# A change to a kernel

A Trainium2 kernel in raw Bass. Each change is traced through the code before it is run; then its result is given, and at the end why.

## The kernel

This version passes the check below. Parts that the changes do not touch are left out, as marked.

~~~python
import math
from contextlib import ExitStack
import numpy as np
import concourse.bass as bass
from concourse import mybir
F32 = mybir.dt.float32
F32R = mybir.dt.float32r
I32 = mybir.dt.int32
ALU = mybir.AluOpType
ACT = mybir.ActivationFunctionType
AX = mybir.AxisListType
P = 128
N_NODES, D = 6250, 512
N_EDGES = 100000
KC = D // P
NT = -(-N_NODES // P)
NP = NT * P
WINDOW_ROWS = NP + P
TJ = 4
GE = TJ * P
NG = -(-N_EDGES // GE)
MUL = 128
# ... lines 23 to 28 left out
AW = D + 1
NW = NG // 2
B_SLOTS, B_LAG = 4, 4
D_SLOTS, D_LAG = 4, 7
# ... lines 33 to 36 left out
GP = NG // 2
def gnn_kernel(nc, x, src_g, dst_rows, dst_cols, attr_cols, feat_g, w_self, w_neigh, b_self, gamma, beta,
               alpha, w_up0, w_up1, w_mlp1, w_mlp2, w_mlp3, w_mlp4, w_out0, w_out1, out):
    table0 = nc.dram_tensor("table0", (NP, D), F32, kind="Internal").ap()
    table1 = nc.dram_tensor("table1", (NP, D), F32, kind="Internal").ap()
    resid = nc.dram_tensor("resid", (NP, D), F32, kind="Internal").ap()
    acc0 = nc.dram_tensor("acc0", (WINDOW_ROWS, AW), F32, kind="Internal").ap()
    meta = nc.dram_tensor("meta", (2, NG), I32, kind="Internal").ap()
    with ExitStack() as ctx:
        def sb(name, shape, dt=F32):
            return ctx.enter_context(nc.sbuf_tensor(name, shape, dt))
        def sem(name):
            return ctx.enter_context(nc.semaphore(name))
        def carve(arena, sizes):
            views, at = [], 0
            for shape in sizes:
                n = math.prod(shape)
                v = arena[:, at:at + n]
                if len(shape) == 2:
                    v = v.rearrange("p (a b) -> p a b", a=shape[0])
                if len(shape) == 3:
                    v = v.rearrange("p (a b c) -> p a b c", a=shape[0], b=shape[1])
                views.append(v)
                at += n
            assert at <= arena.shape[1], (at, arena.shape)
            return views
        big = sb("big", [P, NT * D])
        sel = sb("sel", [P, 4, TJ * P], F32R)
# ... lines 65 to 71 stand in the diff
        eps_t = sb("eps_t", [P, 1])
        ident = sb("ident", [P, P])
        iota_n = sb("iota_n", [P, P])
        window_start = sb("window_start", [P, NT])
        rel = sb("rel", [P, NG * TJ])
# ... lines 77 to 83 stand in the diff
        rstd = sb("rstd", [P, 2, 1])
        shift = sb("shift", [P, 2, 1])
        stats2 = sb("stats2", [P, 2, 6])
        mean_var2 = sb("mean_var2", [P, 2, 2])
        std2 = sb("std2", [P, 2, 1])
        rstd2 = sb("rstd2", [P, 2, 1])
        shift2 = sb("shift2", [P, 2, 1])
# ... lines 91 to 105 stand in the diff
                  (1, HALF), (1, HALF), (2, HALF), (1, 8 * MUL), (1, 8 * MUL), (2, 4 * MUL),
                  (1, NG * TJ * 4), (1, P), (1, P), (1, P), (1, D), (4, MUL)])
        prod = prod_u[:, :, 0:8 * MUL]
        def u_of(b):
# ... lines 110 to 127 stand in the diff
        s_pool_const = sem("s_pool_constants")
        s_meta_made = sem("s_meta_made")
        s_meta_out = sem("s_meta_out")
        s_meta_in = sem("s_meta_in")
        s_setup = sem("s_setup_chain")
        s_zero = sem("s_zero_rows")
        s_zeroed = sem("s_zero_tile")
        ENGINES = 5
        def barrier(eng, n):
            eng.drain().then_inc(s_bar, 1)
            eng.wait_ge(s_bar, ENGINES * n)
        def hold(eng):
            eng.sem_inc(s_held, 1)
        class Chain:
            def __init__(self, eng, s, base=0):
                self.eng, self.s, self.base, self.n = eng, s, base, 0
            def link(self, ins):
# ... lines 145 to 152 stand in the diff
        a_std = sem("a_std")
        a_shift = sem("a_shift")
        a_h = sem("a_h_ready")
        a_T = sem("a_h_transposed")
        a_Tc = sem("a_h_transposed_copied")
        a_mm = sem("a_products")
# ... lines 159 to 167 stand in the diff
                self.idx_in = [sem(f"{name}_idx_in{s}") for s in range(slots)]
# ... lines 169 to 171 left out
                self.lo = sem(f"{name}_lo")
# ... lines 173 to 179 left out
        bx = EdgeSemsB("bx", 1)
# ... lines 181 to 198 stand in the diff
                self.bufs = min(2, slots)
# ... lines 200 to 222 left out
        dx = EdgeSemsD("dx", 1)
# ... lines 224 to 232 stand in the diff
                        with eng.Fori(0, n_more) as w:
# ... lines 234 to 236 left out
        block = ctx.enter_context(nc.Block())
# ... lines 238 to 267 stand in the diff
                sp.dma_start(src_idx[s][:, :], src_g[bass.ds(g, 1), :, :].rearrange("a p j -> (a p) j")
# ... lines 269 to 272 left out
                    idx_b(bm, k, i, s, k)
# ... lines 274 to 288 stand in the diff
            sp.dma_start(w2_sb[:, 0, :], w_mlp2).then_inc(s_dw, 16)
# ... lines 290 to 306 left out
        def _(pool):
            nc.gpsimd.memset(ident[:, :], 0.0).then_inc(s_pool_const, 1)
            nc.gpsimd.memset(ones[:, :].bitcast(F32), 1.0)
            nc.gpsimd.memset(eps_t[:, :], LN_EPS)
            nc.gpsimd.iota(iota_n[:, :], pattern=[[1, P]], base=0, channel_multiplier=0,
# ... lines 312 to 341 stand in the diff
                pool.wait_ge(rows_free, (k + 1) * per_step)
                hold(pool)
            def gather_tile(x_, table, s, j):
                nc.gpsimd.indirect_dma_start(
                    rows[s][:, j * D:(j + 1) * D], None, table,
                    bass.IndirectOffsetOnAxis(ap=src_idx[s][:, j:j + 1], axis=0)).then_inc(x_.rows_in[s], 16)
# ... lines 348 to 374 left out
            def step_b(i, s):
                k = i * B_SLOTS + s
                known = isinstance(k, int)
                if s % 2 == 0 and not (known and k < B_LAG):
                    add_window(bm, acc0, stage_b, k - B_LAG, s // 2, i * 2 + s // 2 - B_LAG // 2,
                               first=known and k == B_LAG)
# ... lines 381 to 388 left out
            def general_b(x_, g, w, k):
                gather_waits(x_, k, 0, k, x_.summed, 1)
                for j in range(TJ):
                    gather_tile(x_, table0, 0, j)
# ... lines 393 to 437 stand in the diff
            pool.sem_inc(dm.lo_p, RING)
# ... lines 439 to 472 left out
            general_pass(pool, dx, general_d)
# ... lines 474 to 504 stand in the diff
            def b_hi(x_, i, s, k):
# ... lines 506 to 516 left out
            def b_round(i, last=False):
                for s in range(B_SLOTS):
                    k = i * B_SLOTS + s
                    if s == 1:
                        act.wait_ge(b_kept, i + 1)
                        nc.scalar.activation(hT_b[:, 0, :], big[:, bass.ds(i * D, D)], ACT.Copy).then_inc(b_hT, 1)
# ... lines 523 to 533 left out
            def general_b(x_, g, w, k):
                b_hi(x_, k, 0, k)
# ... lines 536 to 584 stand in the diff
            act.sem_inc(dm.sum_copied, 1)
# ... lines 586 to 591 left out
            def silu(x_, n, k, s):
                act.wait_ge(x_.layer[n], k + 1)
                to = (h1[:, 0, :], h2[:, 0, :], h3[:, s, :])[n]
                nc.scalar.activation(to, psum[:, 0, 0:HALF], ACT.Silu, scale=scales[n]).then_inc(x_.act[n], 1)
            def copy_sum(x_, k, w):
                act.wait_ge(x_.tile, k * TJ + TJ + RING)
                act.wait_ge(x_.T, w + 1)
                nc.scalar.activation(sum_sb[:, 0, :], flat[:, 3 * D:5 * D], ACT.Copy).then_inc(x_.sum_copied, 1)
# ... lines 600 to 622 left out
                def has(step):
                    return known is None or 0 <= known + step < NG
# ... lines 625 to 664 left out
            general_pass(act, dx, general_d)
# ... lines 666 to 690 stand in the diff
                                               ALU.subtract))
            full, part = divmod(N_EDGES, P)
# ... lines 693 to 728 stand in the diff
                                        iota_n[:, :].unsqueeze(1).to_broadcast([P, TJ, P]),
# ... lines 730 to 738 left out
            def b_lo(x_, s, k):
                for j in range(TJ):
                    dve.wait_ge(x_.hi, k * TJ + j + 1)
                    b = (s % x_.bufs) * TJ + j
                    nc.vector.tensor_tensor(lo_b[:, b, :], rows[s][:, j * D:(j + 1) * D],
                                            hi_b[:, b, :].bitcast(F32), ALU.subtract).then_inc(x_.lo, 1)
            dve.sem_inc(b_kept, 1)
            with dve.Fori(0, NT) as i:
                for s in range(B_SLOTS):
# ... lines 748 to 751 left out
                    if s == 2:
                        dve.wait_ge(b_self_mm, i + 1)
                        nc.vector.tensor_tensor(self_part[:, bass.ds(i * D, D)], psum[:, 4, :], bias_bc[:, :],
                                                ALU.add).then_inc(b_kept, 1)
            barrier(dve, 2)
            def general_b(x_, g, w, k):
                dve.wait_ge(x_.summed, k + 1)
                select(x_, rel_of_window(x_, g, w, k), 0)
# ... lines 760 to 818 stand in the diff
            nc.vector.tensor_scalar(w4_sb[:, 0, 0:3 * MUL], w4_sb[:, 0, 0:3 * MUL], silu_scale, None, ALU.mult)
            nc.vector.tensor_scalar(w4_sb[:, 0, 3 * MUL:], w4_sb[:, 0, 3 * MUL:], silu_scale / math.sqrt(3.0),
                                    None, ALU.mult)
            nc.vector.tensor_scalar(wout_sb[:, :, :], wout_sb[:, :, :], (2 * MUL) ** -0.5 / AVG_NEIGHBORS,
                                    None, ALU.mult).then_inc(s_dw_scaled, 1)
# ... lines 824 to 826 left out
            def products(x_, g, s, k, j):
# ... lines 828 to 830 left out
                s0, s1 = row[:, 0:MUL], row[:, MUL:]
# ... lines 832 to 885 left out
# ... lines 886 to 909 stand in the diff
            def b_step(x_, s, k, bank, w, parts, first=True, last=True):
# ... lines 911 to 913 left out
                for j in range(TJ):
                    sel_j = sel[:, s, j * P:(j + 1) * P]
                    pe.wait_ge(x_.lo, k * TJ + j + 1)
# ... lines 917 to 922 left out
            def self_product(i):
                pe.wait_ge(b_hT, i + 1)
                for c in range(KC):
                    last = nc.tensor.matmul(psum[:, 4, :], hT_b[:, 0, c * P:(c + 1) * P], ws_sb[:, c, :],
                                            start=(c == 0), stop=(c == KC - 1))
                last.then_inc(b_self_mm, 1)
# ... lines 929 to 933 left out
# ... lines 934 to 957 stand in the diff
# ... lines 958 to 962 left out
            def mlp(x_, n, i, s, k):
# ... lines 964 to 970 left out
                nc.tensor.matmul(psum[:, 0, 0:HALF], w, h, start=True, stop=True).then_inc(x_.layer[n], 1)
# ... lines 972 to 1013 left out
                def has(step):
                    return known is None or 0 <= known + step < NG
# ... lines 1016 to 1095 left out
~~~

## The check

Each version is built for the chip and then run in the instruction-level simulator with its race detector on. The run must end, and the outputs must be finite and agree with the reference within bounds. A version can fail by a data race, a semaphore race, a deadlock, NaN or inf, wrong values, a read of memory that it has not written, or a refusal by the build. The simulator fills memory that was never written with NaN and refuses most reads of bytes that still belong to an earlier tile.

## Change 1, to the kernel above

~~~diff
--- before.py
+++ after.py
@@ -65,7 +65,7 @@
         hi = sb("hi", [P, RING, 8 * MUL], F32R)
         lo = sb("lo", [P, RING, 8 * MUL], F32R)
         ones = sb("ones", [P, 2], F32R)
-        work = sb("work", [P, 2 * KC * D + 10 * D])
+        work = sb("work", [P, KC * D + D + 2 * AW + 2 * TJ * D])
         self_part = big
         bias_bc, gamma_bc, beta_bc = sb("bias_bc", [P, D]), sb("gamma_bc", [P, D]), sb("beta_bc", [P, D])
         alpha_bc = sb("alpha_bc", [P, 1])
@@ -77,7 +77,8 @@
         rel_w = sb("rel_w", [P, TJ])
         src_idx = [sb(f"src_idx{s}", [P, TJ], I32) for s in range(B_SLOTS)]
         meta_row = sb("meta_row", [1, 4 * NG], I32)
-        START, MORE, BEFORE = 0, NG, 2 * NG
+        START, MORE, BEFORE, TOTAL = 0, NG, 2 * NG, 3 * NG
+        FIRST, SPAN = 3 * NG + 1, 3 * NG + 2
         stats = sb("stats", [P, 2, 6])
         mean_var = sb("mean_var", [P, 2, 2])
         std = sb("std", [P, 2, 1])
@@ -91,15 +92,19 @@
         deg = sb("deg", [P, 2, 1])
         rdeg = sb("rdeg", [P, 2, 1])
         w_up = sb("w_up", [P, 2, MUL])
-        ws_sb, wn_sb, xt, ht, h_t, hn_t, res_t = carve(
-            work, [(KC, D), (KC, D), (2, D), (2, D), (2, D), (2, D), (2, D)])
+        ws_sb, wn_sb, xt, ht, h_t = carve(work, [(KC, D), (KC, D), (2, D), (2, D), (2, D)])
         _, hT_b, stage_b, rows_in_work = carve(work, [(KC, D), (1, D), (2, AW), (2, TJ * D)])
         rows_alone = sb("rows_alone", [P, B_SLOTS - 2, TJ * D])
+        hn_t, res_t, dst_r, dst_c, start_c = carve(
+            rows_alone[:, :, :].rearrange("p a b -> p (a b)"), [(2, D), (2, D), (2 * GE,), (NG * TJ,), (NG,)])
+        dst_r_i, dst_c_i, start_bc = dst_r[0:GP, :].bitcast(I32), dst_c.bitcast(I32), start_c.bitcast(I32)
+        up_t = rows_alone[:, 0, 0:2 * D].rearrange("p (a b) -> p a b", a=2)
+        zero = lo[:, 0, 0:AW].bitcast(F32)
         rows = [rows_alone[:, 0, :], rows_alone[:, 1, :], rows_in_work[:, 0, :], rows_in_work[:, 1, :]]
         hi_b = hi[:, :, :].rearrange("p a (b n) -> p (a b) n", b=2)
         lo_b = lo[:, :, :].rearrange("p a (b n) -> p (a b) n", b=2)
-        acc_t, res_c, h0_t, y_t, neg_t, x2_t, h2_t, h2T_t, up_t = carve(
-            work, [(2, AW), (2, D), (2, D), (2, D), (1, D), (2, D), (2, D), (1, D), (2, D)])
+        acc_t, res_c, h0_t, y_t, neg_t, x2_t, h2_t, h2T_t = carve(
+            work, [(2, AW), (2, D), (2, D), (2, D), (1, D), (2, D), (2, D), (1, D)])
         (prod_u, q_t, feat_t, h1, h2, h3, sum_sb, sumT_sb, o_sb, attr, w1_sb, w2_sb, w3_sb, w4_sb,
          wout_sb) = carve(
             big, [(RING, 9 * MUL), (RING, 3 * MUL), (D_SLOTS, HALF),
@@ -110,18 +115,19 @@
             return prod_u[:, b, 8 * MUL:]
         def p1_u(b):
             return prod_u[:, b, :].rearrange("p (c v) -> p c v", v=MUL)[:, 0::8, :]
-        _, dst_r, dst_c, start_c = carve(big, [(AW,), (2 * GE,), (NG * TJ,), (NG,)])
-        dst_r_i, dst_c_i, start_bc = dst_r[0:GP, :].bitcast(I32), dst_c.bitcast(I32), start_c.bitcast(I32)
-        least_g, most_g = sb("least_g", [GP, 2], I32), sb("most_g", [GP, 2], I32)
+        least_g = sb("least_g", [GP, 2], I32)
         least = sb("least", [GP, 2], I32)
         more = sb("more", [GP, 2], I32)
         more_f = sb("more_f", [1, NG])
         zero_f = sb("zero_f", [1, NG])
         prefix_f = sb("prefix_f", [1, NG])
+        from_start, from_end = sb("from_start", [1, NG]), sb("from_end", [1, NG])
+        bound_f = sb("bound_f", [1, 2])
         psum = ctx.enter_context(nc.psum_tensor("psum", [P, 8, D], F32))
         flat = psum[:, :, :].rearrange("p b n -> p (b n)")
         s_bar = sem("s_barrier")
         s_held = sem("s_waits_held")
+        s_wn = sem("s_w_neigh_in")
         s_w = sem("s_weights_in")
         s_dst = sem("s_dst_in")
         s_const = sem("s_constants_made")
@@ -145,8 +151,17 @@
                 self.n += 1
                 ins.then_inc(self.s, 1)
                 self.eng.wait_ge(self.s, self.base + self.n)
-        def pair(r, s):
-            return r * 2 + s
+        def rounds(eng, step, last):
+            peel = 5
+            for n in range(peel):
+                step(n, n % 2, n // 2)
+            with eng.Fori(peel // 2, NT // 2) as r:
+                step(2 * r + 1, 1, r)
+                step(2 * r + 2, 0, r + 1)
+            for n in range(NT, last):
+                step(n, n % 2, n // 2)
+        def has(n, back=0, least=0):
+            return not isinstance(n, int) or (0 <= n - back < NT and n >= least)
         a_x_in = [sem(f"a_x_in{s}") for s in range(2)]
         a_chain = sem("a_vector_chain")
         a_var = sem("a_variance")
@@ -159,9 +174,8 @@
         a_hn = sem("a_neigh_copied")
         a_kept = sem("a_transposed_kept")
         a_res = sem("a_resid_made")
-        a_res_out = sem("a_resid_out")
-        a_hn_out = sem("a_table_out")
-        a_out_free = sem("a_stored")
+        a_res_out = [sem(f"a_resid_out{s}") for s in range(2)]
+        a_hn_out = [sem(f"a_table_out{s}") for s in range(2)]
         class EdgeSemsB:
             def __init__(self, name, slots):
                 self.slots = slots
@@ -181,18 +195,17 @@
         b_hT = sem("b_hT_taken")
         b_self_mm = sem("b_self_product")
         b_kept = sem("b_self_kept")
-        c_in = [sem(f"c_in{s}") for s in range(2)]
-        c_chain = sem("c_vector_chain")
+        c_acc_in = [sem(f"c_acc_in{s}") for s in range(2)]
+        c_res_in = [sem(f"c_resid_in{s}") for s in range(2)]
+        c_chain_in, c_chain_out = sem("c_vector_chain_in"), sem("c_vector_chain_out")
         c_var, c_std, c_shift, c_y = sem("c_var"), sem("c_std"), sem("c_shift"), sem("c_y")
+        c_affine = sem("c_affine")
         c_var2, c_std2, c_shift2 = sem("c_var2"), sem("c_std2"), sem("c_shift2")
-        c_x2 = sem("c_x2_made")
-        c_h2 = sem("c_h2_made")
+        c_x2, c_h2 = sem("c_x2_made"), sem("c_h2_made")
         c_T, c_Tc, c_up = sem("c_h2_transposed"), sem("c_h2_transposed_copied"), sem("c_up_products")
         c_upc = sem("c_up_copied")
-        c_affine = sem("c_affine")
-        c_x2_out, c_up_out = sem("c_x2_out"), sem("c_table_out")
-        c_x2_free = sem("c_x2_stored")
-        c_up_free = sem("c_up_stored")
+        c_x2_out = [sem(f"c_x2_out{s}") for s in range(2)]
+        c_up_out = [sem(f"c_table_out{s}") for s in range(2)]
         class EdgeSemsD:
             def __init__(self, name, slots):
                 self.slots = slots
@@ -224,9 +237,12 @@
         s_dw = sem("d_weights_in")
         s_dw_scaled = sem("d_weights_scaled")
         def general_pass(eng, x, step):
-            any_more = eng.value_load(meta_row[0:1, 3 * NG:3 * NG + 1], min_val=0, max_val=NG * NT)
+            any_more = eng.value_load(meta_row[0:1, TOTAL:TOTAL + 1], min_val=0, max_val=NG * NT)
             with eng.If(any_more > 0):
-                with eng.Fori(0, NG) as g:
+                first = eng.value_load(meta_row[0:1, FIRST:FIRST + 1], min_val=0, max_val=NG - 1)
+                span = eng.value_load(meta_row[0:1, SPAN:SPAN + 1], min_val=1, max_val=NG)
+                with eng.Fori(0, span) as n:
+                    g = nc.s_assert_within(first + n, 0, NG - 1)
                     n_more = eng.value_load(meta_row[0:1, bass.ds(g + MORE, 1)], min_val=0, max_val=NT - 1)
                     before = eng.value_load(meta_row[0:1, bass.ds(g + BEFORE, 1)], min_val=0, max_val=NG * NT)
                     with eng.If(n_more > 0):
@@ -238,30 +254,41 @@
         @block.sync
         def _(sp):
             sp.dma_start(dst_r_i[:, :], dst_rows).then_inc(s_dst, 16)
-            sp.dma_start(dst_c_i[:, :], dst_cols).then_inc(s_dst, 16)
-            sp.dma_start(wn_sb, w_neigh.rearrange("(c p) n -> p c n", p=P)).then_inc(s_w, 16)
-            sp.dma_start(ws_sb, w_self.rearrange("(c p) n -> p c n", p=P)).then_inc(s_w, 16)
-            sp.dma_start(bias_bc[:, :], b_self).then_inc(s_w, 16)
-            sp.dma_start(gamma_bc[:, :], gamma).then_inc(s_w, 16)
-            sp.dma_start(beta_bc[:, :], beta).then_inc(s_w, 16)
-            sp.dma_start(alpha_bc[:, :], alpha).then_inc(s_w, 16)
-            sp.dma_start(w_up[:, 0, :], w_up0).then_inc(s_w, 16)
-            sp.dma_start(w_up[:, 1, :], w_up1).then_inc(s_w, 16)
-            def load_x(i, s):
-                t = pair(i, s)
-                sp.wait_ge(a_res, t + 1)
-                sp.dma_start(xt[:, s, :], x[bass.ds(t * P, P), :]).then_inc(a_x_in[s], 16)
-            sp.wait_ge(s_meta_made, 1)
-            sp.dma_start(meta[0, :].rearrange("(p c) -> p c", c=2), least[:, :]).then_inc(s_meta_out, 16)
-            sp.dma_start(meta[1, :].rearrange("(p c) -> p c", c=2), more[:, :]).then_inc(s_meta_out, 16)
-            sp.wait_ge(s_meta_out, 32)
-            sp.dma_start(meta_row[0:1, 0:2 * NG], meta.rearrange("(a r) g -> a (r g)", a=1)).then_inc(s_meta_in, 16)
-            sp.dma_start(start_bc[:, :], meta[0, :].partition_broadcast(P)).then_inc(s_meta_in, 16)
-            with sp.Fori(0, NT // 2) as i:
-                for s in range(2):
-                    load_x(i, s)
-            load_x(NT // 2, 0)
-            sp.wait_ge(s_zeroed, 1)
+            def move_a(n, s, r):
+                if has(n, 2):
+                    sp.wait_ge(a_res, n - 1)
+                if has(n):
+                    sp.dma_start(xt[:, s, :], x[bass.ds(n * P, P), :]).then_inc(a_x_in[s], 16)
+                if has(n, 2):
+                    sp.dma_start(resid[bass.ds((n - 2) * P, P), :], res_t[:, s, :]).then_inc(a_res_out[s], 16)
+                if has(n, 4):
+                    sp.wait_ge(a_hn, n - 3)
+                    sp.dma_start(table0[bass.ds((n - 4) * P, P), :], hn_t[:, s, :]).then_inc(a_hn_out[s], 16)
+                if isinstance(n, int) and n == 1:
+                    sp.dma_start(wn_sb, w_neigh.rearrange("(c p) n -> p c n", p=P)).then_inc(s_wn, 16)
+                    sp.dma_start(dst_c_i[:, :], dst_cols).then_inc(s_dst, 16)
+                    load_rest()
+            def load_rest():
+                sp.wait_ge(s_meta_made, 1)
+                sp.dma_start(meta[0, :].rearrange("(p c) -> p c", c=2), least[:, :]).then_inc(s_meta_out, 16)
+                sp.dma_start(meta[1, :].rearrange("(p c) -> p c", c=2), more[:, :]).then_inc(s_meta_out, 16)
+                sp.dma_start(bias_bc[:, :], b_self).then_inc(s_w, 16)
+                sp.dma_start(gamma_bc[:, :], gamma).then_inc(s_w, 16)
+                sp.dma_start(beta_bc[:, :], beta).then_inc(s_w, 16)
+                sp.dma_start(alpha_bc[:, :], alpha).then_inc(s_w, 16)
+                sp.dma_start(w_up[:, 0, :], w_up0).then_inc(s_w, 16)
+                sp.dma_start(w_up[:, 1, :], w_up1).then_inc(s_w, 16)
+                sp.dma_start(ws_sb, w_self.rearrange("(c p) n -> p c n", p=P)).then_inc(s_w, 16)
+                sp.wait_ge(s_meta_out, 32)
+                sp.dma_start(meta_row[0:1, 0:2 * NG], meta.rearrange("(a r) g -> a (r g)", a=1)
+                             ).then_inc(s_meta_in, 16)
+                sp.dma_start(start_bc[:, :], meta[0, :].partition_broadcast(P)).then_inc(s_meta_in, 16)
+            def landed(out_sems):
+                sp.wait_ge(out_sems[0], (NT + 1) // 2 * 16)
+                sp.wait_ge(out_sems[1], NT // 2 * 16)
+            rounds(sp, move_a, NT + 4)
+            landed(a_res_out)
+            landed(a_hn_out)
             barrier(sp, 1)
             def idx_b(x_, g, i, s, k):
                 sp.wait_ge(x_.summed, k + 1)
@@ -274,15 +301,23 @@
             barrier(sp, 2)
             general_pass(sp, bx, lambda x_, g, w, k: idx_b(x_, g, k, 0, k))
             barrier(sp, 3)
-            def load_c(i, s):
-                t = pair(i, s)
-                sp.wait_ge(c_x2, t + 1)
-                sp.dma_start(acc_t[:, s, :], acc0[bass.ds(t * P, P), :]).then_inc(c_in[s], 16)
-                sp.dma_start(res_c[:, s, :], resid[bass.ds(t * P, P), :]).then_inc(c_in[s], 16)
-            with sp.Fori(0, NT // 2) as i:
-                for s in range(2):
-                    load_c(i, s)
-            load_c(NT // 2, 0)
+            def move_c(n, s, r):
+                if has(n):
+                    if has(n, 2):
+                        sp.wait_ge(c_var, n - 1)
+                    sp.dma_start(acc_t[:, s, :], acc0[bass.ds(n * P, P), :]).then_inc(c_acc_in[s], 16)
+                if has(n, 4):
+                    sp.wait_ge(c_x2, n - 3)
+                if has(n, 2):
+                    sp.dma_start(res_c[:, s, :], resid[bass.ds((n - 2) * P, P), :]).then_inc(c_res_in[s], 16)
+                if has(n, 4):
+                    sp.dma_start(out[bass.ds((n - 4) * P, P), :], x2_t[:, s, :]).then_inc(c_x2_out[s], 16)
+                if has(n, 5):
+                    sp.wait_ge(c_upc, n - 4)
+                    sp.dma_start(table1[bass.ds((n - 5) * P, P), :], up_t[:, 1 - s, :]).then_inc(c_up_out[1 - s], 16)
+            rounds(sp, move_c, NT + 5)
+            landed(c_x2_out)
+            landed(c_up_out)
             barrier(sp, 4)
             sp.dma_start(attr[:, 0, :], attr_cols).then_inc(s_dw, 16)
             sp.dma_start(w1_sb[0:2 * BASIS, 0, :], w_mlp1).then_inc(s_dw, 16)
@@ -312,30 +347,18 @@
                            allow_small_or_imprecise_dtypes=True)
             nc.gpsimd.iota(window_start[:, :], pattern=[[P, NT]], base=0, channel_multiplier=0,
                            allow_small_or_imprecise_dtypes=True)
+            nc.gpsimd.iota(from_start[:, :], pattern=[[1, NG]], base=1, channel_multiplier=0,
+                           allow_small_or_imprecise_dtypes=True)
+            nc.gpsimd.iota(from_end[:, :], pattern=[[-1, NG]], base=NG, channel_multiplier=0,
+                           allow_small_or_imprecise_dtypes=True)
             pool.wait_ge(s_pool_const, 1)
             nc.gpsimd.affine_select(out=ident[:, :], in_=ident[:, :], compare_op=ALU.not_equal, fill=1.0,
                                     base=0, pattern=[[-1, P]], channel_multiplier=1).then_inc(s_const, 1)
             pool.wait_ge(s_zeroed, 1)
             with pool.Fori(0, WINDOW_ROWS // P) as t:
-                pool.dma_start(acc0[bass.ds(t * P, P), :], big[:, 0:AW]).then_inc(s_zero, 16)
-            pool.dma_start(out[NP:WINDOW_ROWS, :], big[:, 0:D]).then_inc(s_zero, 16)
+                pool.dma_start(acc0[bass.ds(t * P, P), :], zero).then_inc(s_zero, 16)
+            pool.dma_start(out[NP:WINDOW_ROWS, :], zero[:, 0:D]).then_inc(s_zero, 16)
             pool.wait_ge(s_zero, 16 * (WINDOW_ROWS // P + 1))
-            pool.sem_inc(a_out_free, 2)
-            def store_a(i, s):
-                t = pair(i, s)
-                pool.wait_ge(a_res, t + 3)
-                hold(pool)
-                pool.dma_start(resid[bass.ds(t * P, P), :], res_t[:, s, :]).then_inc(a_res_out, 16)
-                pool.wait_ge(a_hn, t + 3)
-                hold(pool)
-                pool.dma_start(table0[bass.ds(t * P, P), :], hn_t[:, s, :]).then_inc(a_hn_out, 16)
-                pool.wait_ge(a_res_out, t * 16 + 16)
-                pool.wait_ge(a_hn_out, t * 16 + 16)
-                pool.sem_inc(a_out_free, 1)
-            with pool.Fori(0, NT // 2) as i:
-                for s in range(2):
-                    store_a(i, s)
-            store_a(NT // 2, 0)
             barrier(pool, 1)
             def gather_waits(x_, i, s, k, rows_free, per_step):
                 pool.wait_ge(x_.idx_in[s], (i + 1) * 16)
@@ -393,45 +416,12 @@
                 add_window_alone(x_, acc0, stage_b, g, w, k)
             general_pass(pool, bx, general_b)
             barrier(pool, 3)
-            pool.sem_inc(c_x2_free, 2)
-            pool.sem_inc(c_up_free, 2)
-            def affine_c(t, s):
-                for n in range(2):
-                    pool.wait_ge(c_y, t + 1) if n == 0 else pool.wait_ge(c_affine, t * 2 + 1)
-                    nc.gpsimd.tensor_tensor(y_t[:, s, :], y_t[:, s, :], (gamma_bc, beta_bc)[n][:, :],
-                                            (ALU.mult, ALU.add)[n]).then_inc(c_affine, 1)
-            def store_x2(t, s, first=False):
-                if not first:
-                    pool.wait_ge(c_x2_out, t * 16)
-                    pool.sem_inc(c_x2_free, 1)
-                pool.wait_ge(c_x2, t + 3)
-                hold(pool)
-                pool.dma_start(out[bass.ds(t * P, P), :], x2_t[:, s, :]).then_inc(c_x2_out, 16)
-            def store_up(t, s, first=False):
-                if not first:
-                    pool.wait_ge(c_up_out, t * 16)
-                    pool.sem_inc(c_up_free, 1)
-                pool.wait_ge(c_upc, t + 3)
-                hold(pool)
-                pool.dma_start(table1[bass.ds(t * P, P), :], up_t[:, s, :]).then_inc(c_up_out, 16)
-            affine_c(0, 0)
-            affine_c(1, 1)
-            store_x2(0, 0, first=True)
-            affine_c(2, 0)
-            store_x2(1, 1)
-            store_up(0, 0, first=True)
-            with pool.Fori(1, NT // 2) as i:
-                affine_c(i * 2 + 1, 1)
-                store_x2(i * 2, 0)
-                store_up(i * 2 - 1, 1)
-                affine_c(i * 2 + 2, 0)
-                store_x2(i * 2 + 1, 1)
-                store_up(i * 2, 0)
-            store_x2(NT - 1, 0)
-            store_up(NT - 2, 1)
-            store_up(NT - 1, 0)
-            pool.wait_ge(c_x2_out, NT * 16)
-            pool.wait_ge(c_up_out, NT * 16)
+            def affine_c(n, s, r):
+                pool.wait_ge(c_y, n + 1)
+                nc.gpsimd.tensor_tensor(y_t[:, s, :], y_t[:, s, :], gamma_bc[:, :], ALU.mult).then_inc(c_affine, 1)
+                pool.wait_ge(c_affine, n * 2 + 1)
+                nc.gpsimd.tensor_tensor(y_t[:, s, :], y_t[:, s, :], beta_bc[:, :], ALU.add).then_inc(c_affine, 1)
+            rounds(pool, affine_c, NT)
             barrier(pool, 4)
             pool.sem_inc(dm.stage_free, dm.bufs)
             pool.sem_inc(dx.stage_free, dx.bufs)
@@ -474,31 +464,27 @@
         @block.scalar
         def _(act):
             act.wait_ge(s_const, 1)
-            act.sem_inc(a_hn, 2)
-            def a_front(i, s):
-                t = pair(i, s)
-                act.wait_ge(a_var, t + 1)
-                nc.scalar.activation(std[:, s, :], mean_var[:, s, 1:2], ACT.Sqrt, bias=eps_t[:, :]
-                                     ).then_inc(a_std, 1)
-                act.wait_ge(a_shift, t + 1)
-                act.wait_ge(a_res, t + 1)
-                nc.scalar.activation(ht[:, s, :], xt[:, s, :], ACT.Relu, bias=shift[:, s, :],
-                                     scale=rstd[:, s, :]).then_inc(a_h, 1)
-            def a_back(i, s):
-                t = pair(i, s)
-                act.wait_ge(a_T, t + 1)
-                act.wait_ge(a_kept, t + 1)
-                nc.scalar.activation(h_t[:, s, :], psum[:, s, :], ACT.Copy).then_inc(a_Tc, 1)
-                act.wait_ge(a_mm, t + 1)
-                act.wait_ge(a_out_free, t + 1)
-                nc.scalar.activation(hn_t[:, s, :], psum[:, 2 + s, :], ACT.Copy).then_inc(a_hn, 1)
-            a_front(0, 0)
-            with act.Fori(0, NT // 2) as i:
-                a_front(i, 1)
-                a_back(i, 0)
-                a_front(i + 1, 0)
-                a_back(i, 1)
-            a_back(NT // 2, 0)
+            def a_step(n, s, r):
+                if has(n):
+                    act.wait_ge(a_var, n + 1)
+                    nc.scalar.activation(std[:, s, :], mean_var[:, s, 1:2], ACT.Sqrt, bias=eps_t[:, :]
+                                         ).then_inc(a_std, 1)
+                    act.wait_ge(a_shift, n + 1)
+                    if has(n, 2):
+                        act.wait_ge(a_res, n - 1)
+                    nc.scalar.activation(ht[:, s, :], xt[:, s, :], ACT.Relu, bias=shift[:, s, :],
+                                         scale=rstd[:, s, :]).then_inc(a_h, 1)
+                if has(n, 1):
+                    act.wait_ge(a_T, n)
+                    if has(n, 1, least=3):
+                        act.wait_ge(a_kept, n - 2)
+                    nc.scalar.activation(h_t[:, 1 - s, :], psum[:, 1 - s, :], ACT.Copy).then_inc(a_Tc, 1)
+                if has(n, 2):
+                    act.wait_ge(a_mm, n - 1)
+                    if has(n, 2, least=4):
+                        act.wait_ge(a_hn_out[s], (r - 1) * 16)
+                    nc.scalar.activation(hn_t[:, s, :], psum[:, 2 + s, :], ACT.Copy).then_inc(a_hn, 1)
+            rounds(act, a_step, NT + 2)
             barrier(act, 1)
             act.sem_inc(bm.staged, bm.bufs)
             act.sem_inc(bx.staged, bx.bufs)
@@ -536,49 +522,31 @@
                 b_stage(x_, 0, k, k)
             general_pass(act, bx, general_b)
             barrier(act, 3)
-            act.sem_inc(c_h2, 2)
-            act.sem_inc(c_upc, 2)
-            def c_std1(i, s):
-                act.wait_ge(c_var, pair(i, s) + 1)
-                nc.scalar.activation(std[:, s, :], mean_var[:, s, 1:2], ACT.Sqrt, bias=eps_t[:, :]
-                                     ).then_inc(c_std, 1)
-            def c_norm1(i, s):
-                act.wait_ge(c_shift, pair(i, s) + 1)
-                nc.scalar.activation(y_t[:, s, :], h0_t[:, s, :], ACT.Identity, bias=shift[:, s, :],
-                                     scale=rstd[:, s, :]).then_inc(c_y, 1)
-            def c_norm2(i, s):
-                act.wait_ge(c_var2, pair(i, s) + 1)
-                nc.scalar.activation(std2[:, s, :], mean_var2[:, s, 1:2], ACT.Sqrt, bias=eps_t[:, :]
-                                     ).then_inc(c_std2, 1)
-                act.wait_ge(c_shift2, pair(i, s) + 1)
-                nc.scalar.activation(h2_t[:, s, :], x2_t[:, s, :], ACT.Relu, bias=shift2[:, s, :],
-                                     scale=rstd2[:, s, :]).then_inc(c_h2, 1)
-            def c_copy_T(i, s):
-                act.wait_ge(c_T, pair(i, s) + 1)
-                nc.scalar.activation(h2T_t[:, 0, :], psum[:, s, :], ACT.Copy).then_inc(c_Tc, 1)
-            def c_copy_up(i, s):
-                t = pair(i, s)
-                act.wait_ge(c_up, t + 1)
-                act.wait_ge(c_up_free, t + 1)
-                nc.scalar.activation(up_t[:, s, :], psum[:, 2 + s, :], ACT.Copy).then_inc(c_upc, 1)
-            def c_both(i, s, i1, s1, before=None):
-                if before:
-                    c_copy_up(*before)
-                c_std1(i1, s1)
-                c_norm2(i, s)
-                c_norm1(i1, s1)
-                c_copy_T(i, s)
-            c_std1(0, 0)
-            c_norm1(0, 0)
-            c_both(0, 0, 0, 1)
-            c_both(0, 1, 1, 0, before=(0, 0))
-            with act.Fori(1, NT // 2) as i:
-                c_both(i, 0, i, 1, before=(i - 1, 1))
-                c_both(i, 1, i + 1, 0, before=(i, 0))
-            c_copy_up(NT // 2 - 1, 1)
-            c_norm2(NT // 2, 0)
-            c_copy_T(NT // 2, 0)
-            c_copy_up(NT // 2, 0)
+            def c_step(n, s, r):
+                if has(n):
+                    act.wait_ge(c_var, n + 1)
+                    nc.scalar.activation(std[:, s, :], mean_var[:, s, 1:2], ACT.Sqrt, bias=eps_t[:, :]
+                                         ).then_inc(c_std, 1)
+                if has(n, 3):
+                    act.wait_ge(c_up, n - 2)
+                    if has(n, 3, least=5):
+                        act.wait_ge(c_up_out[1 - s], (r - 2 + s) * 16)
+                    nc.scalar.activation(up_t[:, 1 - s, :], psum[:, 3 - s, :], ACT.Copy).then_inc(c_upc, 1)
+                if has(n, 2):
+                    act.wait_ge(c_var2, n - 1)
+                    nc.scalar.activation(std2[:, s, :], mean_var2[:, s, 1:2], ACT.Sqrt, bias=eps_t[:, :]
+                                         ).then_inc(c_std2, 1)
+                if has(n):
+                    act.wait_ge(c_shift, n + 1)
+                    nc.scalar.activation(y_t[:, s, :], h0_t[:, s, :], ACT.Identity, bias=shift[:, s, :],
+                                         scale=rstd[:, s, :]).then_inc(c_y, 1)
+                if has(n, 2):
+                    act.wait_ge(c_shift2, n - 1)
+                    nc.scalar.activation(h2_t[:, s, :], x2_t[:, s, :], ACT.Relu, bias=shift2[:, s, :],
+                                         scale=rstd2[:, s, :]).then_inc(c_h2, 1)
+                    act.wait_ge(c_T, n - 1)
+                    nc.scalar.activation(h2T_t[:, 0, :], psum[:, s, :], ACT.Copy).then_inc(c_Tc, 1)
+            rounds(act, c_step, NT + 3)
             barrier(act, 4)
             act.sem_inc(dm.act[2], 1)
             act.sem_inc(dx.act[2], 1)
@@ -666,25 +634,53 @@
         @block.vector
         def _(dve):
             setup = Chain(dve, s_setup)
-            nc.vector.memset(big[:, 0:AW], 0.0).then_inc(s_zeroed, 1)
-            dve.wait_ge(s_dst, 32)
+            nc.vector.memset(zero, 0.0).then_inc(s_zeroed, 1)
+            dve.wait_ge(s_dst, 16)
             rows2 = dst_r_i[:, :].rearrange("p (c e) -> p c e", c=2)
             setup.link(nc.vector.tensor_reduce(least_g[:, :], rows2, AX.X, ALU.min))
-            setup.link(nc.vector.tensor_reduce(most_g[:, :], rows2, AX.X, ALU.max))
-            for to, v, op in ((least, least_g, ALU.min), (more, most_g, ALU.max)):
-                setup.link(nc.vector.tensor_tensor(to[:, :], v[:, 0:1].to_broadcast([GP, 2]),
-                                                   v[:, 1:2].to_broadcast([GP, 2]), op))
+            setup.link(nc.vector.tensor_reduce(more[:, :], rows2, AX.X, ALU.max))
+            setup.link(nc.vector.tensor_tensor(least[:, :], least_g[:, 0:1].to_broadcast([GP, 2]),
+                                               least_g[:, 1:2].to_broadcast([GP, 2]), ALU.min))
             setup.link(nc.vector.tensor_tensor(more[:, :], more[:, :], least[:, :], ALU.subtract))
             nc.vector.tensor_scalar(more[:, :], more[:, :], int(math.log2(P)), None, ALU.arith_shift_right
                                     ).then_inc(s_meta_made, 1)
+            def a_step(n, s, r):
+                if has(n):
+                    chain = Chain(dve, a_chain, n * 2)
+                    dve.wait_ge(a_x_in[s], (r + 1) * 16)
+                    chain.link(nc.vector.bn_stats(stats[:, s, :], xt[:, s, :]))
+                    hold(dve)
+                    nc.vector.bn_aggr(mean_var[:, s, :], stats[:, s, :]).then_inc(a_var, 1)
+                    dve.wait_ge(a_std, n + 1)
+                    chain.link(nc.vector.reciprocal(rstd[:, s, :], std[:, s, :]))
+                    nc.vector.tensor_scalar(shift[:, s, :], mean_var[:, s, 0:1], rstd[:, s, :], -1.0,
+                                            ALU.mult, ALU.mult).then_inc(a_shift, 1)
+                if has(n, 1):
+                    dve.wait_ge(a_Tc, n)
+                    nc.vector.tensor_copy(big[:, bass.ds((n - 1) * D, D)], h_t[:, 1 - s, :]).then_inc(a_kept, 1)
+                if has(n):
+                    dve.wait_ge(a_h, n + 1)
+                    if has(n, 2):
+                        dve.wait_ge(a_res_out[s], r * 16)
+                    nc.vector.tensor_tensor(res_t[:, s, :], xt[:, s, :], ht[:, s, :], ALU.add).then_inc(a_res, 1)
+            rounds(dve, a_step, NT + 1)
+            dve.wait_ge(s_dst, 32)
             dve.wait_ge(s_meta_in, 32)
             setup.link(nc.vector.memset(zero_f[:, :], 0.0))
             setup.link(nc.vector.tensor_copy(more_f[:, :], meta_row[0:1, MORE:MORE + NG]))
             setup.link(nc.vector.tensor_tensor_scan(prefix_f[:, :], more_f[:, :], zero_f[:, :], 0.0,
                                                     ALU.add, ALU.add))
-            setup.link(nc.vector.tensor_copy(meta_row[0:1, 3 * NG:3 * NG + 1], prefix_f[0:1, NG - 1:NG]))
+            setup.link(nc.vector.tensor_copy(meta_row[0:1, TOTAL:TOTAL + 1], prefix_f[0:1, NG - 1:NG]))
             setup.link(nc.vector.tensor_tensor(meta_row[0:1, BEFORE:BEFORE + NG], prefix_f[:, :], more_f[:, :],
                                                ALU.subtract))
+            setup.link(nc.vector.tensor_scalar(more_f[:, :], more_f[:, :], 1.0, None, ALU.min))
+            for n, v in enumerate((from_end, from_start)):
+                setup.link(nc.vector.tensor_tensor(v[:, :], v[:, :], more_f[:, :], ALU.mult))
+                setup.link(nc.vector.tensor_reduce(bound_f[:, n:n + 1], v[:, :], AX.X, ALU.max))
+            setup.link(nc.vector.tensor_scalar(meta_row[0:1, FIRST:FIRST + 1], bound_f[:, 0:1], -1.0, float(NG),
+                                               ALU.mult, ALU.add))
+            setup.link(nc.vector.tensor_scalar(meta_row[0:1, SPAN:SPAN + 1], bound_f[:, 1:2], bound_f[:, 0:1],
+                                               -float(NG), ALU.add, ALU.add))
             start_v = start_bc[:, :].unsqueeze(2).to_broadcast([P, NG, TJ])
             setup.link(nc.vector.tensor_tensor(rel[:, :].rearrange("p (g j) -> p g j", j=TJ),
                                                dst_c_i[:, :].rearrange("p (g j) -> p g j", j=TJ), start_v,
@@ -693,36 +689,8 @@
             for p0 in range(part, P, 32):
                 setup.link(nc.vector.memset(rel[p0:p0 + 32, full:full + 1], DEAD))
             setup.link(nc.vector.memset(rel[:, full + 1:], DEAD))
-            dve.wait_ge(s_w, 8 * 16)
-            setup.link(nc.vector.tensor_scalar(w_up[:, :, :], w_up[:, :, :], MUL ** -0.5, None, ALU.mult))
-            dve.wait_ge(s_zero, 16 * (WINDOW_ROWS // P + 1))
-            dve.sem_inc(a_res, 2)
-            dve.sem_inc(a_kept, 2)
-            def a_front(i, s):
-                t = pair(i, s)
-                chain = Chain(dve, a_chain, t * 2)
-                dve.wait_ge(a_x_in[s], (i + 1) * 16)
-                chain.link(nc.vector.bn_stats(stats[:, s, :], xt[:, s, :]))
-                hold(dve)
-                nc.vector.bn_aggr(mean_var[:, s, :], stats[:, s, :]).then_inc(a_var, 1)
-                dve.wait_ge(a_std, t + 1)
-                chain.link(nc.vector.reciprocal(rstd[:, s, :], std[:, s, :]))
-                nc.vector.tensor_scalar(shift[:, s, :], mean_var[:, s, 0:1], rstd[:, s, :], -1.0,
-                                        ALU.mult, ALU.mult).then_inc(a_shift, 1)
-            def a_back(i, s):
-                t = pair(i, s)
-                dve.wait_ge(a_h, t + 1)
-                dve.wait_ge(a_out_free, t + 1)
-                nc.vector.tensor_tensor(res_t[:, s, :], xt[:, s, :], ht[:, s, :], ALU.add).then_inc(a_res, 1)
-                dve.wait_ge(a_Tc, t + 1)
-                nc.vector.tensor_copy(big[:, bass.ds(t * D, D)], h_t[:, s, :]).then_inc(a_kept, 1)
-            a_front(0, 0)
-            with dve.Fori(0, NT // 2) as i:
-                a_front(i, 1)
-                a_back(i, 0)
-                a_front(i + 1, 0)
-                a_back(i, 1)
-            a_back(NT // 2, 0)
+            dve.wait_ge(s_w, 7 * 16)
+            nc.vector.tensor_scalar(w_up[:, :, :], w_up[:, :, :], MUL ** -0.5, None, ALU.mult)
             barrier(dve, 1)
             def select(x_, rel_of, s):
                 nc.vector.tensor_tensor(sel[:, s, :].rearrange("p (j n) -> p j n", j=TJ),
@@ -760,59 +728,47 @@
                 b_lo(x_, 0, k)
             general_pass(dve, bx, general_b)
             barrier(dve, 3)
-            dve.sem_inc(c_x2, 2)
-            IN_LINKS, OUT_LINKS = 5, 4
-            def c_in_a(chain, i, s):
-                t = pair(i, s)
-                dve.wait_ge(c_in[s], (i + 1) * 32)
-                chain.link(nc.vector.tensor_scalar(deg[:, s, :], acc_t[:, s, D:AW], 1.0, None, ALU.max))
-                chain.link(nc.vector.reciprocal(rdeg[:, s, :], deg[:, s, :]))
-                chain.link(nc.vector.scalar_tensor_tensor(
-                    h0_t[:, s, :], acc_t[:, s, 0:D], rdeg[:, s, :], self_part[:, bass.ds(t * D, D)],
-                    ALU.mult, ALU.add))
-                chain.link(nc.vector.bn_stats(stats[:, s, :], h0_t[:, s, :]))
-                hold(dve)
-                nc.vector.bn_aggr(mean_var[:, s, :], stats[:, s, :]).then_inc(c_var, 1)
-            def c_in_b(chain, i, s):
-                dve.wait_ge(c_std, pair(i, s) + 1)
-                chain.link(nc.vector.reciprocal(rstd[:, s, :], std[:, s, :]))
-                nc.vector.tensor_scalar(shift[:, s, :], mean_var[:, s, 0:1], rstd[:, s, :], -1.0,
-                                        ALU.mult, ALU.mult).then_inc(c_shift, 1)
-            def c_out_c(chain, i, s):
-                t = pair(i, s)
-                y = y_t[:, s, :]
-                dve.wait_ge(c_affine, t * 2 + 2)
-                chain.link(nc.vector.tensor_scalar(neg_t[:, 0, :], y, 0.0, alpha_bc[:, :], ALU.min, ALU.mult))
-                chain.link(nc.vector.scalar_tensor_tensor(y, y, 0.0, neg_t[:, 0, :], ALU.max, ALU.add))
-                dve.wait_ge(c_x2_free, t + 1)
-                dve.wait_ge(c_h2, t + 1)
-                nc.vector.tensor_tensor(x2_t[:, s, :], y, res_c[:, s, :], ALU.add).then_inc(c_x2, 1)
-                dve.wait_ge(c_x2, t + 3)
-                chain.link(nc.vector.bn_stats(stats2[:, s, :], x2_t[:, s, :]))
-                hold(dve)
-                nc.vector.bn_aggr(mean_var2[:, s, :], stats2[:, s, :]).then_inc(c_var2, 1)
-            def c_out_d(chain, i, s):
-                dve.wait_ge(c_std2, pair(i, s) + 1)
-                chain.link(nc.vector.reciprocal(rstd2[:, s, :], std2[:, s, :]))
-                nc.vector.tensor_scalar(shift2[:, s, :], mean_var2[:, s, 0:1], rstd2[:, s, :], -1.0,
-                                        ALU.mult, ALU.mult).then_inc(c_shift2, 1)
-            def c_both(i, s, i1, s1):
-                chain = Chain(dve, c_chain, pair(i, s) * (IN_LINKS + OUT_LINKS) + IN_LINKS)
-                c_in_a(chain, i1, s1)
-                c_out_c(chain, i, s)
-                c_out_d(chain, i, s)
-                c_in_b(chain, i1, s1)
-                assert chain.n == IN_LINKS + OUT_LINKS
-            chain = Chain(dve, c_chain)
-            c_in_a(chain, 0, 0)
-            c_in_b(chain, 0, 0)
-            assert chain.n == IN_LINKS
-            with dve.Fori(0, NT // 2) as i:
-                c_both(i, 0, i, 1)
-                c_both(i, 1, i + 1, 0)
-            chain = Chain(dve, c_chain, (NT - 1) * (IN_LINKS + OUT_LINKS) + IN_LINKS)
-            c_out_c(chain, NT // 2, 0)
-            c_out_d(chain, NT // 2, 0)
+            def c_step(n, s, r):
+                if has(n, 2):
+                    dve.wait_ge(c_affine, n * 2 - 2)
+                if has(n):
+                    chain_in = Chain(dve, c_chain_in, n * 5)
+                    dve.wait_ge(c_acc_in[s], (r + 1) * 16)
+                    chain_in.link(nc.vector.tensor_scalar(deg[:, s, :], acc_t[:, s, D:AW], 1.0, None, ALU.max))
+                    chain_in.link(nc.vector.reciprocal(rdeg[:, s, :], deg[:, s, :]))
+                    chain_in.link(nc.vector.scalar_tensor_tensor(
+                        h0_t[:, s, :], acc_t[:, s, 0:D], rdeg[:, s, :], self_part[:, bass.ds(n * D, D)],
+                        ALU.mult, ALU.add))
+                    chain_in.link(nc.vector.bn_stats(stats[:, s, :], h0_t[:, s, :]))
+                    hold(dve)
+                    nc.vector.bn_aggr(mean_var[:, s, :], stats[:, s, :]).then_inc(c_var, 1)
+                if has(n, 2):
+                    chain_out = Chain(dve, c_chain_out, (n - 2) * 4)
+                    y = y_t[:, s, :]
+                    chain_out.link(nc.vector.tensor_scalar(neg_t[:, 0, :], y, 0.0, alpha_bc[:, :], ALU.min, ALU.mult))
+                    chain_out.link(nc.vector.scalar_tensor_tensor(y, y, 0.0, neg_t[:, 0, :], ALU.max, ALU.add))
+                    dve.wait_ge(c_res_in[s], r * 16)
+                    if has(n, 2, least=4):
+                        dve.wait_ge(c_x2_out[s], (r - 1) * 16)
+                        dve.wait_ge(c_h2, n - 3)
+                    nc.vector.tensor_tensor(x2_t[:, s, :], y, res_c[:, s, :], ALU.add).then_inc(c_x2, 1)
+                    dve.wait_ge(c_x2, n - 1)
+                    chain_out.link(nc.vector.bn_stats(stats2[:, s, :], x2_t[:, s, :]))
+                    hold(dve)
+                    nc.vector.bn_aggr(mean_var2[:, s, :], stats2[:, s, :]).then_inc(c_var2, 1)
+                if has(n):
+                    dve.wait_ge(c_std, n + 1)
+                    chain_in.link(nc.vector.reciprocal(rstd[:, s, :], std[:, s, :]))
+                    nc.vector.tensor_scalar(shift[:, s, :], mean_var[:, s, 0:1], rstd[:, s, :], -1.0,
+                                            ALU.mult, ALU.mult).then_inc(c_shift, 1)
+                    assert chain_in.n == 5
+                if has(n, 2):
+                    dve.wait_ge(c_std2, n - 1)
+                    chain_out.link(nc.vector.reciprocal(rstd2[:, s, :], std2[:, s, :]))
+                    nc.vector.tensor_scalar(shift2[:, s, :], mean_var2[:, s, 0:1], rstd2[:, s, :], -1.0,
+                                            ALU.mult, ALU.mult).then_inc(c_shift2, 1)
+                    assert chain_out.n == 4
+            rounds(dve, c_step, NT + 2)
             barrier(dve, 4)
             dve.wait_ge(s_dw, 7 * 16)
             silu_scale = SILU_2MOM * HID ** -0.5
@@ -886,24 +842,23 @@
         @block.tensor
         def _(pe):
             pe.wait_ge(s_const, 1)
-            pe.wait_ge(s_w, 8 * 16)
-            def a_step(i, s):
-                t = pair(i, s)
-                pe.wait_ge(a_h, t + 1)
-                for c in range(KC):
-                    last = nc.tensor.transpose(psum[:, s, c * P:(c + 1) * P], ht[:, s, c * P:(c + 1) * P],
-                                               ident[:, :])
-                last.then_inc(a_T, 1)
-                pe.wait_ge(a_Tc, t + 1)
-                pe.wait_ge(a_hn, t + 1)
-                for c in range(KC):
-                    last = nc.tensor.matmul(psum[:, 2 + s, :], h_t[:, s, c * P:(c + 1) * P], wn_sb[:, c, :],
-                                            start=(c == 0), stop=(c == KC - 1))
-                last.then_inc(a_mm, 1)
-            with pe.Fori(0, NT // 2) as i:
-                for s in range(2):
-                    a_step(i, s)
-            a_step(NT // 2, 0)
+            pe.wait_ge(s_wn, 16)
+            def a_step(n, s, r):
+                if has(n):
+                    pe.wait_ge(a_h, n + 1)
+                    for c in range(KC):
+                        last = nc.tensor.transpose(psum[:, s, c * P:(c + 1) * P], ht[:, s, c * P:(c + 1) * P],
+                                                   ident[:, :])
+                    last.then_inc(a_T, 1)
+                if has(n, 1):
+                    pe.wait_ge(a_Tc, n)
+                    if has(n, 1, least=3):
+                        pe.wait_ge(a_hn, n - 2)
+                    for c in range(KC):
+                        last = nc.tensor.matmul(psum[:, 3 - s, :], h_t[:, 1 - s, c * P:(c + 1) * P],
+                                                wn_sb[:, c, :], start=(c == 0), stop=(c == KC - 1))
+                    last.then_inc(a_mm, 1)
+            rounds(pe, a_step, NT + 1)
             barrier(pe, 1)
             pe.sem_inc(bm.summed, bm.slots)
             pe.sem_inc(bx.summed, bx.slots)
@@ -934,24 +889,21 @@
             barrier(pe, 2)
             general_pass(pe, bx, lambda x_, g, w, k: b_step(x_, 0, k, 0, k, 0))
             barrier(pe, 3)
-            def c_step(i, s):
-                t = pair(i, s)
-                pe.wait_ge(c_h2, t + 3)
+            def c_step(n, s, r):
+                pe.wait_ge(c_h2, n + 1)
                 h = h2_t[:, s, :]
                 nc.tensor.transpose(psum[:, s, 0:P], h[:, 0:MUL], ident[:, :])
                 for m in range(3):
                     last = nc.tensor.transpose(psum[:, s, (m + 1) * P:(m + 2) * P], h[:, MUL + m::3], ident[:, :])
                 last.then_inc(c_T, 1)
-                pe.wait_ge(c_Tc, t + 1)
-                pe.wait_ge(c_upc, t + 1)
+                pe.wait_ge(c_Tc, n + 1)
+                if has(n, 2):
+                    pe.wait_ge(c_upc, n - 1)
                 for m in range(4):
                     last = nc.tensor.matmul(psum[:, 2 + s, m * MUL:(m + 1) * MUL], h2T_t[:, 0, m * P:(m + 1) * P],
                                             w_up[:, min(m, 1), :], start=True, stop=True)
                 last.then_inc(c_up, 1)
-            with pe.Fori(0, NT // 2) as i:
-                for s in range(2):
-                    c_step(i, s)
-            c_step(NT // 2, 0)
+            rounds(pe, c_step, NT)
             barrier(pe, 4)
             pe.wait_ge(s_dw_scaled, 1)
             pe.sem_inc(dm.tile, RING)
~~~

### Trace

1. The diff in order.
- `work` shrinks. `TOTAL, FIRST, SPAN` are added in `meta_row`.
- `hn_t`, `res_t`, `dst_r`, `dst_c`, `start_c` and `up_t` move into `rows_alone`, and `zero` sits in `lo[:, 0, 0:AW]`.
- `most_g` goes; `from_start`, `from_end` and `bound_f` arrive.
- `s_wn` is split from `s_w`. `pair` becomes `rounds`/`has`. Output semaphores become per slot: `a_res_out`, `a_hn_out`, `c_x2_out`, `c_up_out`, `c_acc_in`, `c_res_in`.
- `general_pass` loops over `span` groups from `first`.
- sync takes over the stores (`move_a`, `move_c`), and `dst_cols` is loaded inside `move_a` at n = 1. gpsimd keeps zeroing and `affine_c`.
- scalar, vector and tensor get new steps for phases A and C. vector waits `s_dst` at 16 early and at 32 later.

2. Space and shapes. NT = 49, NG = 196, GP = 98, AW = 513.
- `work` = 2048 + 512 + 1026 + 4096 = 7682 words. The first carve takes 2048 + 2048 + 3·1024 = 7168, the second 7682, the phase C one 1026 + 3·1024 + 512 + 2·1024 + 512 = 7170. All fit.
- `rows_alone` holds 2·2048 = 4096 words, and its carve takes 1024 + 1024 + 1024 + 784 + 196 = 4052.
- `zero` takes 513 of 1024 words. `SPAN` = 590 is below 784.

3. `rounds`. Steps 0..4 are peeled, `Fori(2, 24)` gives n = 5, 6 for r = 2 and n = 47, 48 for r = 23, then 49..last-1 follow. Slots match n % 2 and n // 2, and 2r+2 = 48 passes r+1 = 24. A symbolic n is at least 5, so every `has` with back ≤ 5 or least ≤ 5 is truly met. No step is lost or doubled.

4. Start of sync, by hand.
- `sp.dma_start(dst_r_i[:, :], dst_rows).then_inc(s_dst, 16)`.
- `move_a(0, 0, 0)`: `has(0, 2)` is false, so no wait; xt slot 0 is loaded.
- `move_a(1, 1, 0)`: again no wait; xt slot 1 is loaded, then `wn_sb` with `s_wn`, then `sp.dma_start(dst_c_i[:, :], dst_cols).then_inc(s_dst, 16)`.
- Only then comes `load_rest()`, with `sp.wait_ge(s_meta_made, 1)`.

5. On vector: `nc.vector.memset(zero, 0.0)`, `dve.wait_ge(s_dst, 16)`, then `tensor_reduce(least_g[:, :], rows2, ...)`, which reads `dst_r_i`. Question: do only the increments of `dst_rows` reach 16? Between the two loads sync has no wait at all. Both are in flight and both add 16 to `s_dst`. Under "Why a DMA increments its semaphore by 16 and not by 1", the Trainium skill says the count is made of separate +1 writes per engine, with the sequencer writing the rest at once where fewer engines are used, and that two DMAs in flight on one semaphore can fill each other's count. `dst_rows` covers 98 partitions. Dividing 98 by k ≤ 16 gives k = 14, so 2 increments come at once and 14 with data. Early increments of `dst_cols` (128 partitions, k = 16) can supply the rest.

6. Does another line order them? `s_meta_made` comes from vector after the reductions, but sync waits on it after issuing `dst_cols`. The xt and `wn_sb` loads stand between in issue order only; the same skill page on DMA says completion is not FIFO per issuing engine. Before the change the only wait was 32, the total of both. The wait at 16 can now be met by different increments, and nothing closes that.

7. The rest of the setup. `s_meta_out` and `s_meta_in` are waited at their totals, 32. `s_w` gets bias, gamma, beta, alpha, two `w_up` and `ws_sb` = 7, matching `7 * 16`. `s_wn` has one load. vector waits `s_dst` ≥ 32 before `rel`, so `dst_c_i` is landed there. The setup chain uses one counter in one order.

8. FIRST and SPAN. With first f and last l non-zero groups, `bound_f` = (NG - f, l + 1). FIRST = NG - (NG - f) = f, and SPAN = l + 1 + NG - f - NG = l - f + 1. `more` is now per group against the pair's least, which still covers that group's rows.

9. Phase A, middle trip n = 6, s = 0, r = 3.
- sync waits `a_res` ≥ 5 (tile 4), loads xt, stores tile 4, waits `a_hn` ≥ 3 and stores table tile 2.
- vector waits `a_res_out[0]` ≥ 48: tiles 0, 2, 4. The next increment on that semaphore needs `a_res` of tile 6, after this wait.
- scalar waits `a_hn_out[0]` ≥ 32, tiles 0 and 2, before writing tile 4.
- tensor's bank 0 was freed by `a_Tc` ≥ 5 at step 5; bank 3 gets tile 5 after `a_hn` ≥ 4 (tile 3).
- `h_t` slot 1 is overwritten after `a_kept` ≥ 4 and after `a_mm` ≥ 4, waited at step 5. Ordered.
- The last trips end in `landed` at 400 and 384, the counts of 25 and 24 stores.

10. Phase C, n = 6. The acc load waits `c_var` ≥ 5; the residual load waits `c_x2` ≥ 3 (tile 2). vector needs `c_x2_out[0]` ≥ 32, which includes tile 2's store from sync step 6, itself needing only vector step 4 and scalar step 4. No cycle. scalar copies up tile 3 after `c_up_out[1]` ≥ (3-2+0)·16 = 16, tile 1. `h2T_t` is rewritten after `c_up` ≥ 4. `y_t` slot 0 is rewritten after `c_shift` ≥ 7, behind tile 4's vector work. `h0_t` is safe by `c_affine` ≥ 10. All close.

11. `zero` lies in `lo`; gpsimd waits for its stores at the full `s_zero` before barrier 1, and `lo_b` is first written after that barrier. `up_t` overlies gather rows that are idle in phase C.

12. Weighing. One fault stands: `dve.wait_ge(s_dst, 16)` while two loads, unordered with each other, feed `s_dst`. Its consequence could also be named as a read of `dst_r` not ordered behind its load, but the ambiguity is in the wait itself and is met first. It exists at the kernel's start whatever the values. The forecast is a semaphore race; a pass would need the detector to treat loads on one queue as finishing in order.

Verdict before the run: it fails with a semaphore race (chance of passing: 9 in 100).

### Result

The version failed with a semaphore race.

~~~text
SemaphoreRace: DVE (I-3635) waits for semaphore $104 s_dst_in >= 16, which can be met by SP (I-52) (incremented it to 16) and also by SP (I-56) (incremented it to 32): on hardware the wait may pass after either.
~~~

## Trying a fix

Step 5 found it: DVE (I-3635) is `dve.wait_ge(s_dst, 16)`; SP (I-52) and SP (I-56) are the `dst_rows` and `dst_cols` loads on `s_dst`, $104. A repair can keep the second load out of that count; its own semaphore does so and leaves the issue order alone.

~~~diff
--- before.py
+++ after.py
@@ -131,4 +131,5 @@
         s_w = sem("s_weights_in")
         s_dst = sem("s_dst_in")
+        s_dst_c = sem("s_dst_cols_in")
         s_const = sem("s_constants_made")
         s_pool_const = sem("s_pool_constants")
@@ -267,5 +268,5 @@
                 if isinstance(n, int) and n == 1:
                     sp.dma_start(wn_sb, w_neigh.rearrange("(c p) n -> p c n", p=P)).then_inc(s_wn, 16)
-                    sp.dma_start(dst_c_i[:, :], dst_cols).then_inc(s_dst, 16)
+                    sp.dma_start(dst_c_i[:, :], dst_cols).then_inc(s_dst_c, 16)
                     load_rest()
             def load_rest():
@@ -665,5 +666,5 @@
                     nc.vector.tensor_tensor(res_t[:, s, :], xt[:, s, :], ht[:, s, :], ALU.add).then_inc(a_res, 1)
             rounds(dve, a_step, NT + 1)
-            dve.wait_ge(s_dst, 32)
+            dve.wait_ge(s_dst_c, 16)
             dve.wait_ge(s_meta_in, 32)
             setup.link(nc.vector.memset(zero_f[:, :], 0.0))
~~~

Each of the two semaphores gets one load and is waited at its full 16, so neither wait can be met by another load. `rows2` is read after the first wait and `dst_c_i` after the second. The new risk is one more semaphore against the 256 on the core, of which some are reserved, on a total that left-out lines hide in part. The per-slot counts of phases A and C recount cleanly, but a fault there could still have been hidden by this early one. Chance of passing: 83 in 100.

The patched version passed the check.

The pass confirms that the shared count was the only fault the check finds here; the patched version was not run on a chip. The patch cures it: each wait now asks for the full count of one load. It adds no other order, keeps the early issue of `dst_cols` and gives up only one semaphore. The printed loads of `s_w`, `s_meta_out` and `s_meta_in` are awaited at their totals, so none needs the same mend.

## Why change 1 failed

The rule comes from the message and from the Trainium skill on why a DMA increments its semaphore by 16: with two DMAs in flight on one semaphore, an intermediate value does not say which bytes landed. Before the change, `dve.wait_ge(s_dst, 32)`, the full sum of both loads, stood before the first reduction. A chip could be harmed too: the reductions could read stale `dst_r_i` and give wrong window starts (not run).

The trace in hindsight. Steps 4 to 6 decided it. One detail is false, in step 10: "itself needing only vector step 4 and scalar step 4". The store of tile 2 at sync step 6 needs scalar only up to step 3, because sync step 5 waits `c_upc` at 1 and vector's `c_x2` of step 4 comes before its `c_std` wait. The conclusion of no cycle stands. Step 1 also lists `c_acc_in` and `c_res_in` among output semaphores that become per slot; they are input semaphores split from `c_in`, which was per slot already. The pass of the patched version fits the closures of steps 8 to 11. The k = 14 of step 5 rested on the unprinted DRAM shape of `dst_rows`, and the finding does not need it.

To carry over. When a wait on the sum of several DMAs is split into an early partial wait and a later full one, check that every other load on that semaphore is issued only after that wait, or only after the loads that the wait counts have landed. If one is not, give the separately awaited loads their own semaphores, or add that order.
